# AdaLN sink-and-window attention with shared and routed mixture of experts

A Trainium2 kernel in raw Bass, and a series of changes to it. Each change is traced through the code, then its result is given.

Each engine runs its own program over `B` = 4 sequences of `TPB` = 8 tiles of 128 tokens, and semaphores whose targets are computed from `b` and `j` order them. PE computes the projections, the router logits and the shared expert; `down` leaves each tile's product in `bank[3][:, 0:D]`, and `rank` counts token positions per expert in columns `D` to `D + GROUP * NE` of the same bank. DVE adds each product into `xs` with `add_y`, and routes groups of four tiles with `chosen` and `placed`, which step `rt_ch` `RT_CH` = 11 times per group. Pool scatters the routed rows into `slots`. After the last group, DVE builds the table of expert tiles, raises `tables` to 2, and the engines run the experts in fours before each token's two expert rows are combined.

## The inputs

The reference program's inputs, by name, type and shape:

~~~text
L0_attn_x: float32 [4, 1024, 256]
L0_attn_Wq: float32 [256, 256]
L0_attn_Wk: float32 [256, 256]
L0_attn_Wv: float32 [256, 256]
L0_attn_Wo: float32 [256, 256]
L0_ffn_gate_w: float32 [16, 256]
L0_ffn_w_gate: float32 [16, 256, 128]
L0_ffn_w_up: float32 [16, 256, 128]
L0_ffn_w_down: float32 [16, 128, 256]
L0_ffn_ws_gate: float32 [256, 128]
L0_ffn_ws_up: float32 [256, 128]
L0_ffn_ws_down: float32 [128, 256]
L0_c: float32 [4, 256]
L0_wmod: float32 [256, 1536]
~~~

## The kernel

This version passes the check below. Parts that the changes do not touch are left out, as marked.

~~~python
from contextlib import ExitStack
import concourse.bass as bass
from concourse import mybir
ALU = mybir.AluOpType
ACT = mybir.ActivationFunctionType
AX = mybir.AxisListType
F32 = mybir.dt.float32
BF16 = mybir.dt.bfloat16
I32 = mybir.dt.int32
U32 = mybir.dt.uint32
ds = bass.ds
SP, PE = mybir.EngineType.SP, mybir.EngineType.PE
P = 128
MASKED = -1e30
EPS = 1e-5
SATURATED = 16.6355
UNROLL = 4
SPARE = 2 * UNROLL
def bass_adaln_attention_moe(nc, x, wq, wk, wv, wo, gate_w, w_gate, w_up, w_down, ws_gate, ws_up,
                             ws_down, cond, w_mod, out):
    B, T, D = x.shape
    NE, _, M = w_gate.shape
    H, SINKS, WINDOW = 16, 4, 128
    DH = D // H
    SCALE = DH ** -0.5
    TOPK, ROUTE_SCALE = 2, 2.5
    C = D // P
    CH = H // C
    HG = H // 4
    TPB = T // P
    TILES = B * TPB
    GROUP = 4
    GPB = TPB // GROUP
    CAP = B * T // P + 1
    MAX_TILES = (B * T * TOPK - NE) // P + NE
    MAX_TILES += -MAX_TILES % UNROLL
    MIN_TILES = B * T * TOPK // P
    TABLE = MAX_TILES + UNROLL
    ROWS = (NE * CAP + SPARE) * P
    NB = B * SINKS
    DA = DH + 1
    DX = D + 2
    PAD = 2.0 ** 20
    NR = NE + 2 * M
    assert WINDOW == P and D == 2 * P and M == P and H * SINKS == 64
    with ExitStack() as ctx:
        def sb(name, shape, dt=F32):
            return ctx.enter_context(nc.sbuf_tensor(name, shape, dt))
        def sem(name):
            return ctx.enter_context(nc.semaphore(name))
        slots = nc.dram_tensor("slots", (ROWS, DX), F32, kind="Internal").ap()
        ys = nc.dram_tensor("ys", (TOPK * B * T + TABLE * P, D), F32, kind="Internal").ap()
        mod_rows_out = nc.dram_tensor("mod_rows_out", (B, 4 * D), F32, kind="Internal").ap()
        bank = [ctx.enter_context(nc.psum_tensor(f"bank{i}", [P, 512], F32)) for i in range(8)]
        ident = sb("ident", [P, P])
        ident_b = sb("ident_b", [P, P], BF16)
        before_b = sb("before_b", [P, P], BF16)
        ones_b = sb("ones_b", [P, P], BF16)
        causal_b = sb("causal_b", [P, P], BF16)
        small_mask_b = sb("small_mask_b", [NB, B * H * SINKS], BF16)
# ... lines 61 to 94 left out
        GA, SB_, CB, GB = range(4)
        NORMED = slice(0, 2), slice(2, TPB - 1), slice(TPB - 1, TPB)
# ... lines 97 to 99 left out
        def norm_no(b, n):
            return norms.index(f"{n}{b}") + 1
        PT_BANK = 6, 6, 4, 6, 5
# ... lines 103 to 153 left out
        mask_b = sb("mask_b", [P, GROUP, NE], BF16)
        mask_sum = sb("mask_sum", [P, NE])
        counted_b = sb("counted_b", [P, 2, NE], BF16)
        place = sb("place", [P, GROUP, NE])
        at_place = sb("at_place", [P, TOPK, GROUP, NE])
        slot_f = sb("slot_f", [P, TOPK, GROUP])
        slot_i = sb("slot_i", [P, TOPK, TPB], I32)
        val_all = sb("val_all", [P, TOPK, TILES])
        e_neg = sb("e_neg", [P, TOPK * TILES])
        score = sb("score", [P, TOPK, TILES])
        total = sb("total", [P, TILES])
        w_tok = sb("w_tok", [P, TOPK * TILES])
        steps_no = sb("steps_no", [P, TABLE])
        row_no = sb("row_no", [P, CAP - 1])
        n_e = sb("n_e", [P, NE])
        over = sb("over", [P, NE, CAP - 1])
        nt_e = sb("nt_e", [P, NE])
        ones_row = sb("ones_row", [P, NE])
        end_e = sb("end_e", [P, NE])
        tile_e = sb("tile_e", [P, TABLE])
        jump = sb("jump", [1, NE])
        past = wmod_flat[:, 0:TABLE * NE].rearrange("p (t e) -> p t e", e=NE)
        past_jump = wmod_flat[0:1, TABLE * NE:2 * TABLE * NE].rearrange("p (t e) -> p t e", e=NE)
        past_rows = sb("past_rows", [1, TABLE])
        n_over = sb("n_over", [1, MAX_TILES // UNROLL])
        n_fours = sb("n_fours", [1, 1])
        tab = sb("tab", [1, 2 * TABLE], I32)
        misc = sb("misc", [1, NE + 1], I32)
        xt = p_flat[:, 0:UNROLL * DX].rearrange("p (k d) -> p k d", d=DX)
        pt_flat = pt_win[:].rearrange("p h n -> p (h n)")
        y_sb = pt_flat[:, 0:UNROLL * D].rearrange("p (k d) -> p k d", d=D)
        row_f = sb("row_f", [P, UNROLL])
        row_all = sb("row_all", [P, TABLE], I32)
        row_i = sb("row_i", [P, UNROLL], I32)
        QUAD = 4
        RING = NE * C * 2 * M // (QUAD * TOPK * D)
        got = w_gu[:].rearrange("p (t n d) -> p t n d", n=TOPK, d=D)
        names = """
        ld_cond ld_wmod ld_small ld_wqk ld_wv ld_ws ld_exp x_small pad_dmas
        const setup_t cond_ready mod_ps mod_rows mod_ready col_ps
        col_ready mod_out mod_in sm_gate_ps sm_gate_sb
        sm_veps sm_rs sm_xnr sm_chain sm_hr sm_proj sm_vps sm_kqr sm_vr sm_log sm_sub sm_exp sm_ptp sm_ptr
        sm_ops sm_or sm_otp sm_otr sm_out sm_done
        at_ch at_xn at_xnt at_h at_q at_k at_v at_qs at_ks at_vs at_log at_sub
        at_exp at_pt at_pts at_o at_on at_ot at_ots at_out at_x
        ln_ch ln_veps ln_rstd h_cent h_ready wsd_ready
        tr_ps tr_sb gu_ps tanh_ready act_ch act_ready aps_ready act_t_sb y_ps y_added lg_ready top_ch rt_ch masks rank_ps
        rank_read slots_ready
        cnt_ps tb tables row_copied waited_apart e_ready part_ready both_ready gated_ready out_ready saved
        """.split()
        S = {n: sem(n) for n in names}
# ... lines 205 to 211 left out
        def xcols(t):
            return xs[:, ds(t * D, D)]
        def mbc(b, kind, n=1):
            return mod_bc[:, ds(b * (4 * D) + kind * D, n * D)]
        class Chain:
            def __init__(self, eng, s, i=0, per=0, at=0):
                self.eng, self.s, self.i, self.per, self.n = eng, s, i, per, at
            def done(self, ins, alone=False):
                ins.then_inc(self.s, 1)
                self.n += 1
                wait = wait_apart if alone else type(self.eng).wait_ge
                wait(self.eng, self.s, self.i * self.per + self.n)
        def wait_apart(eng, s, value):
            eng.wait_ge(s, value)
            if not isinstance(value, int):
                eng.sem_inc(S["waited_apart"], 1)
        def pad_experts(eng, engine, first):
            rows = nc.values_load_multi_w_load_instructions(
                misc[0:1, first:first + NE // 2], (engine,), min_val=0, max_val=ROWS - P,
                skip_runtime_bounds_check_because="a count of at most all tokens, on its expert's first row")[1]
            for row in rows:
                eng.dma_start(slots[ds(row, P), :], pads[:]).then_inc(S["pad_dmas"], 16)
        def tile_count(eng):
            last4 = eng.value_load(misc[0:1, NE:NE + 1], min_val=MIN_TILES // UNROLL - 1,
                                   max_val=MAX_TILES // UNROLL - 1)
            return last4, eng.snap(last4 + 1)
        def table(engine, first, n, top):
            return nc.values_load_multi_w_load_instructions(
                tab[0:1, ds(first, n)], (engine,), min_val=0, max_val=top,
                skip_runtime_bounds_check_because="the experts' numbers and tiles are clamped where the table is made")[1]
# ... lines 242 to 292 left out
            def load(row, k):
                sp.dma_start(xt[:, k, :], slots[ds(row, P), :]).then_inc(xt_in[k], 16)
# ... lines 295 to 306 left out
            def load_rows(q):
                at = q % RING * QUAD
                sp.dma_start(got[:, at:at + QUAD, :, :],
                             ys[q * QUAD * TOPK * P:(q + 1) * QUAD * TOPK * P, :]
                             .rearrange("(t p n) d -> p t n d", t=QUAD, n=TOPK)).then_inc(got_in[q % RING], 16)
# ... lines 312 to 323 left out
        def _(pool):
# ... lines 325 to 357 left out
            c.done(pool.affine_select(out=before_b[:], in_=before_b[:], pattern=[[-1, P]], compare_op=ALU.is_ge,
                                      fill=1.0, base=0, channel_multiplier=1))
            c.done(pool.memset(ones_b[:], 1.0))
            c.done(pool.memset(v_aug[:], 1.0))
            c.done(pool.memset(counted_b[:], 0.0))
            c.done(pool.memset(pads[:], 0.0))
            c.done(pool.memset(pads[:, D:D + 1], PAD))
            c.done(pool.iota(token2[:], pattern=[[2 * P, TILES]], base=0, channel_multiplier=2,
                             allow_small_or_imprecise_dtypes=True))
            c.done(pool.iota(pad_row[:], pattern=[[P, TABLE]], base=TOPK * B * T, channel_multiplier=1,
                             allow_small_or_imprecise_dtypes=True))
            c.done(pool.memset(ones_row[:], 1.0))
            c.done(pool.iota(expert_no[:], pattern=[[1, NE]], base=0, channel_multiplier=0,
                             allow_small_or_imprecise_dtypes=True))
            c.done(pool.iota(expert_row[:], pattern=[[CAP * P, NE]], base=0, channel_multiplier=0,
                             allow_small_or_imprecise_dtypes=True))
            c.done(pool.iota(steps_no[:], pattern=[[1, TABLE]], base=0, channel_multiplier=0,
                             allow_small_or_imprecise_dtypes=True))
            c.done(pool.iota(row_no[:], pattern=[[P, CAP - 1]], base=0, channel_multiplier=0,
                             allow_small_or_imprecise_dtypes=True))
            assert c.n == N_CONST
            def rsqrt(b, n, r):
                pool.wait_ge(S["ln_veps"], norm_no(b, n))
                pool.tensor_tensor(rstd[:, r], veps[:, r], minus_half[:, r], ALU.pow).then_inc(S["ln_rstd"], 1)
# ... lines 382 to 394 left out
            for b in range(B):
                rsqrt(b, 1, NORMED[1])
                if b > 0:
                    pool.wait_ge(S["slots_ready"], b * GPB)
                    scatter(GROUP)
                    scatter(GROUP + 1)
                    pool.wait_ge(S["y_ps"], b * TPB)
                pool.tensor_tensor(wsd_gated[:], wsd_sb[:], mbc(b, GB), ALU.mult).then_inc(S["wsd_ready"], 1)
                if b > 0:
                    scatter(GROUP + 2)
                    scatter(GROUP + 3)
                pool.wait_ge(S["slots_ready"], b * GPB + 1)
                scatter(0)
                if b + 1 < B:
# ... lines 409 to 412 left out
                scatter(3)
            pool.wait_ge(S["slots_ready"], B * GPB)
            for j in range(GROUP, TPB):
                scatter(j)
# ... lines 417 to 438 left out
        def _(act):
# ... lines 440 to 444 left out
            act.wait_ge(S["ld_cond"], 16)
            act.activation(cond_act[:], cond_in[:], ACT.Silu).then_inc(S["cond_ready"], 1)
            act.wait_ge(S["setup_t"], 1)
            copy(cond_t[:].rearrange("p c b -> p (c b)"), bank[0][:, 0:C * B]).then_inc(S["cond_ready"], 1)
# ... lines 449 to 457 left out
            def tanh(b, j):
                act.wait_ge(S["gu_ps"], b * TPB + j)
                act.activation(sg[:, (j - 1) % UNROLL, :], bank[1][:, NE:NE + M], ACT.Tanh, scale=0.5)\
                    .then_inc(S["tanh_ready"], 1)
            def act_copy(b, j):
                act.wait_ge(S["aps_ready"], b * TPB + j - 1)
                copy(act_t[:, (j - 2) % UNROLL, :], bank[2][:, 0:P]).then_inc(S["act_t_sb"], 1)
            def h_copy(b, j):
                act.wait_ge(S["tr_ps"], b * TPB + j + 1)
                copy(ht[:, j % UNROLL, :, :].rearrange("p c n -> p (c n)"), bank[0][:, 0:D]).then_inc(S["tr_sb"], 1)
# ... lines 468 to 512 left out
                        second_keys(b, range(3, CH))
                        act.wait_ge(S["at_v"], b + 1)
                        copy(v_aug[:, :, 0:DH], bank[6][:, 0:D].rearrange("p (h s) -> p h s", s=DH))\
                            .then_inc(S["at_vs"], 1)
                    elif j == 1:
                        at_exp(b, 0)
                    elif j == 2:
                        at_exp(b, 1)
                        at_exp(b, 2)
                    elif j == 3:
                        at_exp(b, 3)
                        at_exp(b, 4)
                        at_probs(b, 2)
            tanh(B, 0)
            act_copy(B, 0)
            act_copy(B, 1)
            act.wait_ge(S["tables"], 1)
            pad_experts(act, mybir.EngineType.Activation, NE // 2)
            act.activation(e_neg[:], val_all[:].rearrange("p k t -> p (k t)"), ACT.Exp, scale=-1.0)\
                .then_inc(S["e_ready"], 1)
            act.wait_ge(S["tables"], 2)
            last4, fours = tile_count(act)
            def ex_h(k, n):
                act.wait_ge(ex_tr_ps[k], n)
                copy(ht[:, k, :, :].rearrange("p c n -> p (c n)"), bank[k % 2][:, 0:D]).then_inc(ex_ht[k], 1)
            def ex_s(k, n):
                act.wait_ge(ex_gu_ps[k], n)
                act.activation(sg[:, k, :], bank[2 + k % 2][:, 0:M], ACT.Silu).then_inc(ex_silu[k], 1)
            ex_h(0, 1)
            for k in range(UNROLL):
                ex_h((k + 1) % UNROLL, 1 if k < UNROLL - 1 else 2)
                ex_s(k, 1)
            with act.Fori(1, fours) as u:
                n = act.snap(u + 1)
                for k in range(UNROLL - 1):
                    ex_h(k + 1, n)
                    ex_s(k, n)
                ex_h(0, n + 1)
                ex_s(UNROLL - 1, n)
            for t in range(TILES):
                q, k = t // QUAD, t % (RING * QUAD)
# ... lines 554 to 557 left out
        def _(pe):
            mm = nc.tensor.matmul
            def transpose(o, i):
                n = i.shape[0]
                return nc.tensor.transpose(o, i, ident[0:n, 0:n])
# ... lines 563 to 574 left out
            for s in range(2 * C):
                for k in range(C):
                    last = mm(bank[2][:, s * B:(s + 1) * B], wmod_sb[:, k, s * P:(s + 1) * P], cond_t[:, k, :],
                              start=(k == 0), stop=(k == C - 1))
            last.then_inc(S["col_ps"], 1)
# ... lines 580 to 583 left out
            for n in (1, 2):
                for k in range(C):
                    last = mm(bank[4 + n][0:B, :], cond_t[:, k, :], wmod_sb[:, k, n * 2 * D:(n + 1) * 2 * D],
                              start=(k == 0), stop=(k == C - 1))
            last.then_inc(S["mod_ps"], 1)
# ... lines 589 to 593 left out
            for n, w in enumerate((wk_sb, wq_sb)):
                for c in range(C):
                    o = (n * C + c) * NB
                    for k in range(C):
                        last = mm(bank[1][:, o:o + NB], w[:, k, c * P:(c + 1) * P],
                                  sm_h[:, k, n, :, :].rearrange("p b i -> p (b i)"), start=(k == 0),
                                  stop=(k == C - 1))
# ... lines 601 to 603 left out
            for b in range(B):
                for k in range(C):
                    last = mm(bank[2 + b // 2][0:H * SINKS, (b % 2) * D:(b % 2 + 1) * D],
                              sm_hrep[:, (k * B + b) * H * SINKS:(k * B + b + 1) * H * SINKS], wv_sb[:, k, :],
                              start=(k == 0), stop=(k == C - 1))
            last.then_inc(S["sm_vps"], 1)
            pe.wait_ge(S["mod_ready"], 1)
            pe.wait_ge(S["const"], N_CONST)
            mm(bank[6][0:NB, 0:D], pick_rows[:], mod[:, 2 * D:3 * D], start=True, stop=True)\
                .then_inc(S["sm_gate_ps"], 1)
            pe.wait_ge(S["sm_kqr"], 1 + C)
            logits = bank[4][0:NB, 0:B * H * SINKS].rearrange("q (b h k) -> q b h k", b=B, h=H)
            mm(bank[4][0:NB, 0:B * H * SINKS], ident_b[0:NB, 0:NB], small_mask_b[:], start=True, stop=False,
               skip_group_check=True)
            for c in range(C):
                last = mm(logits.rearrange("q b (c i) k -> q c i b k", c=C)[:, c], sm_q_t[:, c, :],
                          sink_kt[:, c, :, :].rearrange("p i (b k) -> p i b k", b=B), start=False,
                          stop=(c == C - 1), skip_group_check=True)
            last.then_inc(S["sm_log"], 1)
            pe.wait_ge(S["sm_exp"], 1)
# ... lines 624 to 630 left out
            for b in range(B):
                last = mm(bank[6][0:NB, 0:H * DA], sm_pt[:, b, :], sink_v[:, b * H * DA:(b + 1) * H * DA],
                          start=(b == 0), stop=(b == B - 1))
            last.then_inc(S["sm_ops"], 1)
# ... lines 635 to 641 left out
            for k in range(C):
                last = mm(bank[7][0:NB, 0:D], sm_ot[:, k, :], wo_sb[:, k, :], start=(k == 0), stop=(k == C - 1))
            last.then_inc(S["sm_out"], 1)
            pe.wait_ge(S["ld_ws"], 48)
            def at_qkv(b):
                pe.wait_ge(S["at_h"], b * C + C)
                for w, c, o, s in ((wk_sb, 0, bank[5][:, 0:P], "at_k"), (wq_sb, 0, bank[4][:, 0:P], None),
                                   (wq_sb, 1, bank[4][:, P:2 * P], None), (wk_sb, 1, bank[4][:, 2 * P:3 * P], "at_q")):
                    for k in range(C):
                        last = mm(o, w[:, k, c * P:(c + 1) * P], at_ht[:, k, :], start=(k == 0), stop=(k == C - 1))
                    if s:
                        last.then_inc(S[s], 1)
                for k in range(C):
                    last = mm(bank[6][:, 0:D], at_ht[:, k, :], wv_sb[:, k, :], start=(k == 0), stop=(k == C - 1))
                last.then_inc(S["at_v"], 1)
            def at_sinks(b):
                pe.wait_ge(S["at_qs"], b * 2 + 1)
                for c in range(C):
                    last = mm(bank[7][:, c * CH * SINKS:(c + 1) * CH * SINKS], qt[:, c, :],
                              sink_kt[:, c, :, ds(b * SINKS, SINKS)], start=True, stop=True)
                last.then_inc(S["at_log"], 1)
            def at_logits(b, g):
# ... lines 664 to 666 left out
                if g == 0:
                    pe.wait_ge(S["at_ks"], b + 1)
                    pe.wait_ge(S["at_qs"], b * 2 + 2)
                mm(o, ident_b[:], causal_b[:].unsqueeze(1).to_broadcast([P, 4, P]), start=True, stop=False,
                   skip_group_check=True)
                c, i = divmod(4 * g, CH)
                mm(o, qt[:, c, :], kt_bd[:, c, i:i + 4, :].rearrange("p i n -> p (i n)"), start=False, stop=True,
                   skip_group_check=True).then_inc(S["at_log"], 1)
            def at_probs_t(b, g):
                (wait_apart if g == HG else type(pe).wait_ge)(pe, S["at_exp"], b * (HG + 1) + g + 1)
# ... lines 677 to 685 left out
            def at_values(b):
                wait_apart(pe, S["at_pts"], b * (HG + 1) + HG + 1)
                mm(bank[7][:, 0:H * DA], pt_sink[:], sink_v[:, ds(b * (H * DA), H * DA)], start=True, stop=False,
                   skip_group_check=True)
                for h in range(H):
                    last = mm(bank[7][:, h * DA:(h + 1) * DA], pt_win[:, h, :], v_aug[:, h, :], start=False,
                              stop=(h == H - 1), skip_group_check=True)
                last.then_inc(S["at_o"], 1)
            def at_out_t(b):
# ... lines 695 to 699 left out
            def at_project(b):
                pe.wait_ge(S["at_ots"], b + 1)
                for k in range(C):
                    last = mm(bank[5][:, 0:D], o_t[:, k, :], wo_sb[:, k, :], start=(k == 0), stop=(k == C - 1))
                last.then_inc(S["at_out"], 1)
            def tr(b, j):
# ... lines 706 to 709 left out
            def gate_up(b, j, first=False):
# ... lines 711 to 714 left out
                for k in range(C):
                    last = mm(bank[1][:, 0:NR], ht[:, (j - 1) % UNROLL, k, :], w_route[:, k, :],
                              start=(k == 0), stop=(k == C - 1))
                last.then_inc(S["gu_ps"], 1)
            def act_tr(b, j, first=False):
                pe.wait_ge(S["act_ready"], b * TPB + j - 1)
                if not first or j >= 3:
                    pe.wait_ge(S["act_t_sb"], b * TPB + j - 2)
                transpose(bank[2][:, 0:P], act_sb[:, (j - 2) % UNROLL, :]).then_inc(S["aps_ready"], 1)
            def down(b, j, first=False):
                pe.wait_ge(S["act_t_sb"], b * TPB + j - 2)
                if j == 3:
                    pe.wait_ge(S["wsd_ready"], b + 1)
                if not first or j >= 4:
                    pe.wait_ge(S["y_added"], b * TPB + j - 3)
                if j == 2 or j == GROUP + 2:
                    pe.wait_ge(S["rank_read"], b * GPB + j // GROUP)
                mm(bank[3][:, 0:D], act_t[:, (j - 3) % UNROLL, :], wsd_gated[:], start=True, stop=True)\
                    .then_inc(S["y_ps"], 1)
            def rank(b, j):
                g = 1 if j == 1 else 0
                pe.wait_ge(S["masks"], b * GPB + 1 - g)
                pe.wait_ge(S["y_added"], b * TPB + j - 3)
                o = bank[3][:, D:D + GROUP * NE]
                mm(o, ones_b[:], counted_b[:, g, :].unsqueeze(1).to_broadcast([P, GROUP, NE]), start=True,
                   stop=False, skip_group_check=True)
                last = mm(o, before_b[:], mask_b[:].rearrange("p t e -> p (t e)"), start=False, stop=False,
                          skip_group_check=True)
                for i in range(GROUP - 1):
                    last = mm(bank[3][:, D + (i + 1) * NE:D + GROUP * NE], ones_b[:],
                              mask_b[:, i:i + 1, :].to_broadcast([P, GROUP - 1 - i, NE]), start=False,
                              stop=(i == GROUP - 2), skip_group_check=True)
                last.then_inc(S["rank_ps"], 1)
            for b in range(B):
# ... lines 749 to 770 left out
                    if before or j >= 2:
                        act_tr(b, j, b == 0)
                    if (before and j == 1) or j == GROUP + 1:
                        rank(b, j)
                    if j == 5:
                        at_project(b)
                    elif j == TPB - 1 and b + 1 < B:
                        at_tr(b + 1)
                    tr(b, j)
                    if before or j >= 3:
                        down(b, j, b == 0)
                    if j == 3:
                        at_probs_t(b, 2)
                    elif j == 4:
                        at_values(b)
            gate_up(B, 0)
            act_tr(B, 0)
            down(B, 0)
            act_tr(B, 1)
            rank(B, 1)
            down(B, 1)
            down(B, 2)
            pe.wait_ge(S["rank_read"], B * GPB)
            pe.wait_ge(S["rt_ch"], RT_CH * GPB * B)
            mm(bank[0][:, 0:NE], ones_b[:], counted_b[:, 0, :], start=True, stop=True).then_inc(S["cnt_ps"], 1)
            pe.wait_ge(S["tables"], 2)
            pe.wait_ge(S["ld_exp"], 16 * (2 * C + 1))
            last4, fours = tile_count(pe)
            def ex_tr(k, n):
                pe.wait_ge(xt_in[k], n * 16)
                for c in range(C):
                    last = transpose(bank[k % 2][:, c * P:(c + 1) * P], xt[:, k, c * P:(c + 1) * P])
                last.then_inc(ex_tr_ps[k], 1)
            def ex_gu(k, e, n):
                pe.wait_ge(ex_ht[k], n)
                for c in range(C):
                    last = mm(bank[2 + k % 2][:, 0:2 * M], ht[:, k, c, :], w_gu[:, ds(e + c * NE * 2 * M, 2 * M)],
                              start=(c == 0), stop=(c == C - 1))
                last.then_inc(ex_gu_ps[k], 1)
            def ex_at(k, n):
                pe.wait_ge(ex_act_sb[k], n)
                transpose(bank[4 + k % 2][:, 0:P], act_sb[:, k, :]).then_inc(ex_at_ps[k], 1)
            def ex_dn(k, e, n):
                pe.wait_ge(ex_at_sb[k], n)
                mm(bank[6 + k % 2][:, 0:D], act_t[:, k, :], w_dn[:, ds(e, D)], start=True, stop=True)\
                    .then_inc(ex_y_ps[k], 1)
            e = table(PE, 0, UNROLL, (NE - 1) * 2 * M)
# ... lines 818 to 838 left out
        def _(dve):
# ... lines 840 to 842 left out
            def at_norm(b, at):
                at.done(v.bn_stats(at_stats[:], xcols(b * TPB + TPB - 1)), alone=True)
                at.done(v.bn_aggr(at_mv[:], at_stats[:]))
                v.tensor_scalar(at_rs[:, 0:1], at_mv[:, 1:2], EPS, None, ALU.add).then_inc(S["ln_veps"], 1)
            def at_xn(b):
                dve.wait_ge(S["ln_rstd"], norm_no(b, "a"))
                v.tensor_scalar(at_xn_sb[:], xcols(b * TPB + TPB - 1), at_mv[:, 0:1], at_rs[:, 1:2], ALU.subtract,
                                ALU.mult).then_inc(S["at_xn"], 1)
# ... lines 851 to 856 left out
            def at_keys(b):
                dve.wait_ge(S["at_k"], b + 1)
                v.tensor_tensor(kt_bd[:, 0, :, :], bank[5][:, 0:P].unsqueeze(1).to_broadcast([P, CH, P]),
                                own_rows[:].unsqueeze(2).to_broadcast([P, CH, P]), ALU.mult).then_inc(S["at_ks"], 1)
            def at_sink_max(b, at):
                dve.wait_ge(S["at_log"], b * (HG + 1) + 1)
                at.done(v.tensor_reduce(m_sink[:], ls, AX.X, ALU.max))
# ... lines 864 to 869 left out
            def at_sinks_less_max(b):
                v.tensor_tensor(p_sink[:], ls, m_all[:].unsqueeze(2).to_broadcast([P, H, SINKS]), ALU.subtract)\
                    .then_inc(S["at_sub"], 1)
# ... lines 873 to 883 left out
            def norm_stats(b, n, ln):
                r = range(TPB)[NORMED[n]]
                for j in r:
                    v.bn_stats(st[:, j, :], xcols(b * TPB + j)).then_inc(S["ln_ch"], 1)
                    ln.n += 1
                dve.wait_ge(S["ln_ch"], ln.n)
                for j in r:
                    v.bn_aggr(mv[:, j, :], st[:, j, :]).then_inc(S["ln_ch"], 1)
                    ln.n += 1
                dve.wait_ge(S["ln_ch"], ln.n)
                v.tensor_scalar(veps[:, NORMED[n]], mv[:, NORMED[n], 1], EPS, None, ALU.add)\
                    .then_inc(S["ln_veps"], 1)
            def h_tile(b, j, first):
                dve.wait_ge(S["ln_rstd"], norm_no(b, 0 if j < 2 else 1 if j < TPB - 1 else 2))
                v.scalar_tensor_tensor(centred[:, j % 2, :], xcols(b * TPB + j), mv[:, j, 0:1], mbc(b, CB),
                                       ALU.subtract, ALU.mult).then_inc(S["h_cent"], 1)
                if not first:
                    dve.wait_ge(scattered[j // 2], b * (2 * 16 * TOPK))
                wait_apart(dve, S["h_cent"], b * TPB + j + 1)
                v.scalar_tensor_tensor(h_sb[:, j, 0:D], centred[:, j % 2, :], rstd[:, j:j + 1], mbc(b, SB_),
                                       ALU.mult, ALU.add).then_inc(S["h_ready"], 1)
            def activation(b, j):
                k = (j - 1) % TPB
                dve.wait_ge(S["tanh_ready"], b * TPB + j)
                v.scalar_tensor_tensor(act_sb[:, k % UNROLL, :], sg[:, k % UNROLL, :], 1.0, bank[1][:, NE + M:NR],
                                       ALU.add, ALU.mult).then_inc(S["act_ch"], 1)
                v.tensor_scalar(logit[:, k, :], bank[1][:, 0:NE], SATURATED, None, ALU.min)\
                    .then_inc(S["lg_ready"], 1)
                wait_apart(dve, S["act_ch"], b * TPB + j)
                v.scalar_tensor_tensor(act_sb[:, k % UNROLL, :], bank[1][:, NE:NE + M], 0.5,
                                       act_sb[:, k % UNROLL, :], ALU.mult, ALU.mult).then_inc(S["act_ready"], 1)
                wait_apart(dve, S["lg_ready"], b * TPB + j)
                v.max(top_v[:, k, :], logit[:, k, :]).then_inc(S["top_ch"], 1)
                wait_apart(dve, S["top_ch"], b * (2 * TPB) + 2 * j - 1)
                v.max_index(top_i[:, k, :], top_v[:, k, :], logit[:, k, :]).then_inc(S["top_ch"], 1)
            def add_y(b, j):
                dve.wait_ge(S["y_ps"], b * TPB + j - 2)
                x = xcols(b * TPB + j - 3)
                v.tensor_tensor(x, x, bank[3][:, 0:D], ALU.add).then_inc(S["y_added"], 1)
            def chosen(b, j):
                first = b * TPB + j - GROUP
                g = 1 if j == 0 else 0
                r = slice(g * GROUP, (g + 1) * GROUP)
                rt = Chain(dve, S["rt_ch"], b, GPB * RT_CH, -g * RT_CH)
                dve.wait_ge(S["top_ch"], b * (2 * TPB) + 2 * j)
                v.tensor_copy(val_all[:, :, ds(first, GROUP)], top_v[:, r, 0:TOPK].rearrange("p t k -> p k t"))\
                    .then_inc(S["rt_ch"], 1)
                rt.n += 1
                rt.done(v.tensor_copy(top_if[:], top_i[:, r, 0:TOPK]))
                for n in range(TOPK):
                    rt.done(v.tensor_tensor(hot[:, n, :, :], expert_no[:].unsqueeze(1).to_broadcast([P, GROUP, NE]),
                                            top_if[:, :, n:n + 1].to_broadcast([P, GROUP, NE]), ALU.is_equal))
                for col, src in ((D, token2[:, ds(first, GROUP)]), (D + 1, top_if[:, :, 0])):
                    v.tensor_copy(h_sb[:, r, col], src).then_inc(S["rt_ch"], 1)
                    rt.n += 1
                v.tensor_tensor(mask_b[:], hot[:, 0, :, :], hot[:, 1, :, :], ALU.add).then_inc(S["masks"], 1)
                dve.wait_ge(S["masks"], b * GPB + 1 - g)
                rt.done(v.tensor_reduce(mask_sum[:], mask_b[:].rearrange("p t e -> p e t"), AX.X, ALU.add))
                return rt
            def placed(b, j, rt):
                g = 1 if j == 1 else 0
                dve.wait_ge(S["rank_ps"], b * GPB + 1 - g)
                wait_apart(dve, S["y_ps"], b * TPB + j - 2)
                v.tensor_tensor(place[:], bank[3][:, D:D + GROUP * NE].rearrange("p (t e) -> p t e", e=NE),
                                expert_row[:].unsqueeze(1).to_broadcast([P, GROUP, NE]), ALU.add)\
                    .then_inc(S["rank_read"], 1)
                rt.done(v.tensor_tensor(counted_b[:, 1 - g, :], counted_b[:, g, :], mask_sum[:], ALU.add))
                dve.wait_ge(S["rank_read"], b * GPB + 1 - g)
                for n in range(TOPK):
                    rt.done(v.tensor_tensor(at_place[:, n, :, :], place[:], hot[:, n, :, :], ALU.mult))
                rt.done(v.tensor_reduce(slot_f[:], at_place[:], AX.X, ALU.add))
                r = slice(g * GROUP, (g + 1) * GROUP)
                v.tensor_copy(slot_i[:, :, r], slot_f[:]).then_inc(S["slots_ready"], 1)
            dve.wait_ge(S["ld_small"], 48 * B)
            ch = Chain(dve, S["sm_chain"])
            ch.done(v.bn_stats(sm_stats[:], sm_in))
            ch.done(v.bn_aggr(sm_mv[:], sm_stats[:]))
            v.tensor_scalar(sm_rstd[:, 0:1], sm_mv[:, 1:2], EPS, None, ALU.add).then_inc(S["sm_veps"], 1)
            dve.wait_ge(S["sm_rs"], 1)
            v.tensor_scalar(sm_xn, sm_in, sm_mv[:, 0:1], sm_rstd[:, 1:2], ALU.subtract, ALU.mult)\
                .then_inc(S["sm_xnr"], 1)
            dve.wait_ge(S["col_ps"], 1)
            v.tensor_copy(mod_col[:, 0:C * B], bank[2][:, 0:C * B]).then_inc(S["col_ready"], 1)
            v.tensor_scalar(mod_col[:, C * B:2 * C * B], bank[2][:, C * B:2 * C * B], 1.0, None, ALU.add)\
                .then_inc(S["col_ready"], 1)
            dve.wait_ge(S["col_ready"], 2)
            dve.wait_ge(S["setup_t"], 2)
# ... lines 971 to 1042 left out
            for b in range(B):
                first = b == 0
                h_tile(b, 0, first)
                if not first:
                    add_y(b - 1, 7)
                    activation(b, 0)
                at_keys(b)
                if not first:
                    rt = chosen(b, 0)
                h_tile(b, 1, first)
                if not first:
                    add_y(b, 0)
                else:
                    dve.wait_ge(S["x_small"], 16 * B)
# ... lines 1057 to 1061 left out
                if not first:
                    placed(b, 1, rt)
                    add_y(b, 1)
                at_less_max(b, 1, at)
                activation(b, 2)
                at_less_max(b, 2, at)
                h_tile(b, 3, first)
                if not first:
                    add_y(b, 2)
                activation(b, 3)
                at_less_max(b, 3, at)
                at_sinks_less_max(b)
                h_tile(b, 4, first)
                add_y(b, 3)
                activation(b, 4)
                rt = chosen(b, 4)
                h_tile(b, 5, first)
                add_y(b, 4)
                at_normalise(b, at)
                activation(b, 5)
                h_tile(b, 6, first)
                at_add(b, at)
                placed(b, 5, rt)
                add_y(b, 5)
                activation(b, 6)
                if b + 1 < B:
                    dve.wait_ge(ld_x[b + 1], 16)
                    at_norm(b + 1, at)
                    norm_stats(b + 1, 0, ln)
                dve.wait_ge(S["at_x"], b + 1)
                norm_stats(b, 2, ln)
                if b + 1 < B:
                    at_xn(b + 1)
                h_tile(b, 7, first)
                add_y(b, 6)
                if b + 1 < B:
                    at_modulate(b + 1)
                activation(b, 7)
                if b + 1 < B:
                    norm_stats(b + 1, 1, ln)
            add_y(B - 1, 7)
            activation(B, 0)
            add_y(B, 0)
            rt = chosen(B, 0)
            placed(B, 1, rt)
            add_y(B, 1)
            add_y(B, 2)
            dve.wait_ge(S["cnt_ps"], 1)
            dve.wait_ge(S["slots_ready"], B * GPB)
            tb = Chain(dve, S["tb"])
            tb.done(v.tensor_copy(n_e[:], bank[0][:, 0:NE]))
            v.tensor_tensor(misc[:, 0:NE], n_e[0:1, :], expert_row[0:1, :], ALU.add).then_inc(S["tables"], 1)
            tb.done(v.tensor_tensor(over[:], n_e[:].unsqueeze(2).to_broadcast([P, NE, CAP - 1]),
                                    row_no[:].unsqueeze(1).to_broadcast([P, NE, CAP - 1]), ALU.is_gt))
            tb.done(v.tensor_reduce(nt_e[:], over[:], AX.X, ALU.add))
            tb.done(v.tensor_tensor_scan(end_e[:], ones_row[:], nt_e[:], 0.0, ALU.mult, ALU.add))
            tb.done(v.tensor_scalar(jump[:], nt_e[0:1, :], -float(P), float(CAP * P), ALU.mult, ALU.add))
            tb.done(v.tensor_tensor(past, steps_no[:].unsqueeze(2).to_broadcast([P, TABLE, NE]),
                                    end_e[:].unsqueeze(1).to_broadcast([P, TABLE, NE]), ALU.is_ge))
            tb.done(v.tensor_tensor(past_jump, past[0:1, :, :], jump[:].unsqueeze(1).to_broadcast([1, TABLE, NE]),
                                    ALU.mult))
            tb.done(v.tensor_reduce(past_rows[:], past_jump, AX.X, ALU.add))
            tb.done(v.tensor_reduce(tile_e[:], past, AX.X, ALU.add))
            tb.done(v.tensor_tensor(n_over[:], end_e[0:1, NE - 1:NE].to_broadcast([1, MAX_TILES // UNROLL]),
                                    steps_no[0:1, 0:MAX_TILES:UNROLL], ALU.is_gt))
            tb.done(v.tensor_scalar(tile_e[:], tile_e[:], float(NE - 1), None, ALU.min))
            tb.done(v.tensor_reduce(n_fours[:], n_over[:], AX.X, ALU.add))
            tb.done(v.tensor_scalar(tab[:, 0:TABLE], tile_e[0:1, :], float(2 * M), None, ALU.mult))
            tb.done(v.scalar_tensor_tensor(tab[:, TABLE:2 * TABLE], steps_no[0:1, :], float(P), past_rows[:], ALU.mult,
                                           ALU.add))
            v.tensor_scalar(misc[:, NE:NE + 1], n_fours[:], -1.0, None, ALU.add).then_inc(S["tables"], 1)
            dve.wait_ge(S["e_ready"], 1)
            sc = score[:].rearrange("p k t -> p (k t)")
            tb.done(v.tensor_scalar(e_neg[:], e_neg[:], 1.0, None, ALU.add))
            tb.done(v.reciprocal(sc, e_neg[:]))
            tb.done(v.tensor_tensor(total[:], score[:, 0, :], score[:, 1, :], ALU.add))
            tb.done(v.tensor_scalar(total[:], total[:], 1e-20, None, ALU.add))
            tb.done(v.reciprocal(total[:], total[:]))
            for n in range(TOPK):
                tb.done(v.scalar_tensor_tensor(w_tok[:, n * TILES:(n + 1) * TILES], score[:, n, :], ROUTE_SCALE,
                                              total[:], ALU.mult, ALU.mult))
            dve.wait_ge(S["tables"], 2)
            last4, fours = tile_count(dve)
            def ex_act(k, n):
                dve.wait_ge(ex_silu[k], n)
                v.tensor_tensor(act_sb[:, k, :], bank[2 + k % 2][:, M:2 * M], sg[:, k, :], ALU.mult)\
                    .then_inc(ex_act_sb[k], 1)
            def ex_at(k, n):
                dve.wait_ge(ex_at_ps[k], n)
                v.tensor_copy(act_t[:, k, :], bank[4 + k % 2][:, 0:P]).then_inc(ex_at_sb[k], 1)
            def ex_y(k, n, stored):
                dve.wait_ge(ex_y_ps[k], n)
# ... lines 1154 to 1171 left out
            with dve.Fori(2, fours) as u:
                n = dve.snap(u + 1)
                for k in range(UNROLL):
                    rows(u * UNROLL + k, k, n)
                    ex_act(k, n)
                    ex_at((k - 1) % UNROLL, n if k >= 1 else u)
                    ex_y((k - 2) % UNROLL, n if k >= 2 else u, u if k >= 2 else u - 1)
            ex_at(UNROLL - 1, fours)
            ex_y(UNROLL - 2, fours, last4)
            ex_y(UNROLL - 1, fours, last4)
            for t in range(TILES):
                k = t % (RING * QUAD)
                dve.wait_ge(S["part_ready"], t + 1)
                v.scalar_tensor_tensor(got[:, k, 1, :], got[:, k, 1, :], w_tok[:, t + TILES:t + TILES + 1],
                                       got[:, k, 0, :], ALU.mult, ALU.add).then_inc(S["both_ready"], 1)
                dve.wait_ge(S["both_ready"], t + 1)
                v.tensor_tensor(got[:, k, 0, :], got[:, k, 1, :], mbc(t // TPB, GB), ALU.mult)\
                    .then_inc(S["gated_ready"], 1)
N_CONST = 31
RT_CH = 11
_INS = ["L0_attn_x", "L0_attn_Wq", "L0_attn_Wk", "L0_attn_Wv", "L0_attn_Wo", "L0_ffn_gate_w", "L0_ffn_w_gate",
        "L0_ffn_w_up", "L0_ffn_w_down", "L0_ffn_ws_gate", "L0_ffn_ws_up", "L0_ffn_ws_down", "L0_c", "L0_wmod"]
_OUTS = [((4, 1024, 256), "float32")]
def kernel(**inputs):
    import numpy as _np
    import concourse.bacc as _bacc
    from concourse import mybir as _mybir
    from concourse.bass_utils import run_bass_kernel_spmd as _run
    nc = _bacc.Bacc("TRN2", target_bir_lowering=False, num_devices=1)
    arrays, args = {}, []
    for name in _INS:
        a = _np.ascontiguousarray(inputs[name])
        arrays[f"in_{name}_dram"] = a
        args.append(nc.dram_tensor(f"in_{name}_dram", a.shape, _mybir.dt.from_np(a.dtype), kind="ExternalInput").ap())
    for i, (shape, dtype) in enumerate(_OUTS):
        dt = _mybir.dt.from_np(_np.dtype(dtype))
        args.append(nc.dram_tensor(f"out_{i}_dram", shape, dt, kind="ExternalOutput").ap())
    bass_adaln_attention_moe(nc, *args)
    r = _run(nc, [arrays], core_ids=[0])
    got = tuple(r.results[0][f"out_{i}_dram"] for i in range(len(_OUTS)))
    return got[0]
~~~

## The check

Each version is built for the chip and then run in the instruction-level simulator with its race detector on. The run must end, and the outputs must be finite and agree with the reference within bounds. A version can fail by a data race (a PSUM bank conflict among them), a semaphore race, a deadlock, NaN or inf, wrong values, a read of memory that it has not written, or a refusal by the build. The simulator fills memory that was never written with NaN and refuses most reads of bytes that still belong to an earlier tile.

## Change 1, to the kernel above

~~~diff
--- before.py
+++ after.py
@@ -177,6 +177,7 @@
         past_rows = sb("past_rows", [1, TABLE])
         n_over = sb("n_over", [1, MAX_TILES // UNROLL])
         n_fours = sb("n_fours", [1, 1])
+        silu_first = sb("silu_first", [1, 1])
         tab = sb("tab", [1, 2 * TABLE], I32)
         misc = sb("misc", [1, NE + 1], I32)
         xt = p_flat[:, 0:UNROLL * DX].rearrange("p (k d) -> p k d", d=DX)
@@ -530,6 +531,7 @@
             pad_experts(act, mybir.EngineType.Activation, NE // 2)
             act.activation(e_neg[:], val_all[:].rearrange("p k t -> p (k t)"), ACT.Exp, scale=-1.0)\
                 .then_inc(S["e_ready"], 1)
+            act.activation(silu_first[:], ones_row[0:1, 0:1], ACT.Silu)
             act.wait_ge(S["tables"], 2)
             last4, fours = tile_count(act)
             def ex_h(k, n):
@@ -789,10 +791,9 @@
             act_tr(B, 1)
             rank(B, 1)
             down(B, 1)
+            pe.wait_ge(S["rt_ch"], RT_CH * GPB * B - AFTER_COUNTED)
+            mm(bank[0][:, 0:NE], ones_b[:], counted_b[:, 0, :], start=True, stop=True).then_inc(S["cnt_ps"], 1)
             down(B, 2)
-            pe.wait_ge(S["rank_read"], B * GPB)
-            pe.wait_ge(S["rt_ch"], RT_CH * GPB * B)
-            mm(bank[0][:, 0:NE], ones_b[:], counted_b[:, 0, :], start=True, stop=True).then_inc(S["cnt_ps"], 1)
             pe.wait_ge(S["tables"], 2)
             pe.wait_ge(S["ld_exp"], 16 * (2 * C + 1))
             last4, fours = tile_count(pe)
@@ -942,12 +943,12 @@
                 return rt
             def placed(b, j, rt):
                 g = 1 if j == 1 else 0
+                rt.done(v.tensor_tensor(counted_b[:, 1 - g, :], counted_b[:, g, :], mask_sum[:], ALU.add))
                 dve.wait_ge(S["rank_ps"], b * GPB + 1 - g)
                 wait_apart(dve, S["y_ps"], b * TPB + j - 2)
                 v.tensor_tensor(place[:], bank[3][:, D:D + GROUP * NE].rearrange("p (t e) -> p t e", e=NE),
                                 expert_row[:].unsqueeze(1).to_broadcast([P, GROUP, NE]), ALU.add)\
                     .then_inc(S["rank_read"], 1)
-                rt.done(v.tensor_tensor(counted_b[:, 1 - g, :], counted_b[:, g, :], mask_sum[:], ALU.add))
                 dve.wait_ge(S["rank_read"], b * GPB + 1 - g)
                 for n in range(TOPK):
                     rt.done(v.tensor_tensor(at_place[:, n, :, :], place[:], hot[:, n, :, :], ALU.mult))
@@ -1104,13 +1105,12 @@
             add_y(B, 0)
             rt = chosen(B, 0)
             placed(B, 1, rt)
-            add_y(B, 1)
-            add_y(B, 2)
             dve.wait_ge(S["cnt_ps"], 1)
             dve.wait_ge(S["slots_ready"], B * GPB)
             tb = Chain(dve, S["tb"])
             tb.done(v.tensor_copy(n_e[:], bank[0][:, 0:NE]))
             v.tensor_tensor(misc[:, 0:NE], n_e[0:1, :], expert_row[0:1, :], ALU.add).then_inc(S["tables"], 1)
+            add_y(B, 1)
             tb.done(v.tensor_tensor(over[:], n_e[:].unsqueeze(2).to_broadcast([P, NE, CAP - 1]),
                                     row_no[:].unsqueeze(1).to_broadcast([P, NE, CAP - 1]), ALU.is_gt))
             tb.done(v.tensor_reduce(nt_e[:], over[:], AX.X, ALU.add))
@@ -1130,6 +1130,7 @@
             tb.done(v.scalar_tensor_tensor(tab[:, TABLE:2 * TABLE], steps_no[0:1, :], float(P), past_rows[:], ALU.mult,
                                            ALU.add))
             v.tensor_scalar(misc[:, NE:NE + 1], n_fours[:], -1.0, None, ALU.add).then_inc(S["tables"], 1)
+            add_y(B, 2)
             dve.wait_ge(S["e_ready"], 1)
             sc = score[:].rearrange("p k t -> p (k t)")
             tb.done(v.tensor_scalar(e_neg[:], e_neg[:], 1.0, None, ALU.add))
@@ -1189,6 +1190,7 @@
                     .then_inc(S["gated_ready"], 1)
 N_CONST = 31
 RT_CH = 11
+AFTER_COUNTED = 3
 _INS = ["L0_attn_x", "L0_attn_Wq", "L0_attn_Wk", "L0_attn_Wv", "L0_attn_Wo", "L0_ffn_gate_w", "L0_ffn_w_gate",
         "L0_ffn_w_up", "L0_ffn_w_down", "L0_ffn_ws_gate", "L0_ffn_ws_up", "L0_ffn_ws_down", "L0_c", "L0_wmod"]
 _OUTS = [((4, 1024, 256), "float32")]
~~~

The change moves the count matmul before `down(B, 2)`, the `counted_b` update to the start of `placed`, and the last two `add_y` calls into the table code, and adds a Silu into `silu_first`. Two things are to be checked: whether the lowered `rt_ch` wait covers the last write of `counted_b`, and whether `add_y(B, 2)` finishes reading `bank[3]` before an expert matmul writes it.

`chosen` steps `rt_ch` seven times, and `placed` now begins with the `counted_b` update as step eight; the two products into `at_place` and the sum into `slot_f` are nine to eleven. The last group starts from 4 * 22 - 11 = 77, so its write of `counted_b[:, 0, :]` is step 85. PE waits for `RT_CH * GPB * B - AFTER_COUNTED` = 88 - 3 = 85. That wait covers the write.

`add_y(B, 2)` now follows the `misc` write that raises `tables` to 2. It waits for `y_ps` at 32, reads `bank[3][:, 0:D]` and takes `y_added` to 32. PE has finished `down(B, 2)`, whose own wait was for 31, and goes on when `tables` is 2. That value stands for DVE work up to the `misc` write and no further.

For `k` = 1, `ex_gu` writes `bank[2 + k % 2]`, which is `bank[3]`. It waits for `ex_ht[1]`, which ACT raises in `ex_h(1, 1)`, ahead of `ex_s(0, 1)`; that call waits for PE's `ex_tr_ps`, and ACT's last wait on DVE was for `tables`. The expert write and DVE's read share the bank on all partitions without an order: a data race.

Verdict: it fails with a data race.

Result: the version failed with a data race.

~~~text
PsumBankConflict: PSUM bank conflict (core 0): PE WRITE(bank3) and the earlier DVE READ(bank3) both use PSUM bank 3, partitions 0-31, and nothing orders them: the earlier instruction is DVE instruction #601 and engine PE is only synchronized with DVE instructions through #600. Two engines may not access one 2048-byte PSUM bank within the same 32-partition quadrant at the same time, reads included and whether or not their bytes overlap (here partitions 0-127 on DVE and 0-127 on PE): the bank is one single-ported RAM per partition and the hardware does not arbitrate. On trn2 the NEFF runs to completion and NRT reports TRAINIUM_NC_ERROR_TYPE_PSUM_COLLISION (NRT_EXEC_COMPLETED_WITH_ERR, code 1004), a colliding read can return corrupted data and a colliding Activation or DVE write is mostly dropped; measured for every pairing of a PE write, an Activation read or write and a DVE read or write in one block, clean across quadrants and across banks. Order the two with a semaphore wait, or put them on different banks. (neuron-cc's scheduler fences such pairs, in a pass concourse does not run; Tile serializes the accesses to each PSUM bank.)
[cut]
~~~

## Change 2, to the kernel above

~~~diff
--- before.py
+++ after.py
@@ -177,6 +177,7 @@
         past_rows = sb("past_rows", [1, TABLE])
         n_over = sb("n_over", [1, MAX_TILES // UNROLL])
         n_fours = sb("n_fours", [1, 1])
+        silu_first = sb("silu_first", [1, 1])
         tab = sb("tab", [1, 2 * TABLE], I32)
         misc = sb("misc", [1, NE + 1], I32)
         xt = p_flat[:, 0:UNROLL * DX].rearrange("p (k d) -> p k d", d=DX)
@@ -530,6 +531,7 @@
             pad_experts(act, mybir.EngineType.Activation, NE // 2)
             act.activation(e_neg[:], val_all[:].rearrange("p k t -> p (k t)"), ACT.Exp, scale=-1.0)\
                 .then_inc(S["e_ready"], 1)
+            act.activation(silu_first[:], ones_row[0:1, 0:1], ACT.Silu)
             act.wait_ge(S["tables"], 2)
             last4, fours = tile_count(act)
             def ex_h(k, n):
@@ -789,10 +791,9 @@
             act_tr(B, 1)
             rank(B, 1)
             down(B, 1)
+            pe.wait_ge(S["rt_ch"], RT_CH * GPB * B - AFTER_COUNTED)
+            mm(bank[0][:, 0:NE], ones_b[:], counted_b[:, 0, :], start=True, stop=True).then_inc(S["cnt_ps"], 1)
             down(B, 2)
-            pe.wait_ge(S["rank_read"], B * GPB)
-            pe.wait_ge(S["rt_ch"], RT_CH * GPB * B)
-            mm(bank[0][:, 0:NE], ones_b[:], counted_b[:, 0, :], start=True, stop=True).then_inc(S["cnt_ps"], 1)
             pe.wait_ge(S["tables"], 2)
             pe.wait_ge(S["ld_exp"], 16 * (2 * C + 1))
             last4, fours = tile_count(pe)
@@ -942,12 +943,12 @@
                 return rt
             def placed(b, j, rt):
                 g = 1 if j == 1 else 0
+                rt.done(v.tensor_tensor(counted_b[:, 1 - g, :], counted_b[:, g, :], mask_sum[:], ALU.add))
                 dve.wait_ge(S["rank_ps"], b * GPB + 1 - g)
                 wait_apart(dve, S["y_ps"], b * TPB + j - 2)
                 v.tensor_tensor(place[:], bank[3][:, D:D + GROUP * NE].rearrange("p (t e) -> p t e", e=NE),
                                 expert_row[:].unsqueeze(1).to_broadcast([P, GROUP, NE]), ALU.add)\
                     .then_inc(S["rank_read"], 1)
-                rt.done(v.tensor_tensor(counted_b[:, 1 - g, :], counted_b[:, g, :], mask_sum[:], ALU.add))
                 dve.wait_ge(S["rank_read"], b * GPB + 1 - g)
                 for n in range(TOPK):
                     rt.done(v.tensor_tensor(at_place[:, n, :, :], place[:], hot[:, n, :, :], ALU.mult))
@@ -1104,13 +1105,12 @@
             add_y(B, 0)
             rt = chosen(B, 0)
             placed(B, 1, rt)
-            add_y(B, 1)
-            add_y(B, 2)
             dve.wait_ge(S["cnt_ps"], 1)
             dve.wait_ge(S["slots_ready"], B * GPB)
             tb = Chain(dve, S["tb"])
             tb.done(v.tensor_copy(n_e[:], bank[0][:, 0:NE]))
             v.tensor_tensor(misc[:, 0:NE], n_e[0:1, :], expert_row[0:1, :], ALU.add).then_inc(S["tables"], 1)
+            add_y(B, 1)
             tb.done(v.tensor_tensor(over[:], n_e[:].unsqueeze(2).to_broadcast([P, NE, CAP - 1]),
                                     row_no[:].unsqueeze(1).to_broadcast([P, NE, CAP - 1]), ALU.is_gt))
             tb.done(v.tensor_reduce(nt_e[:], over[:], AX.X, ALU.add))
@@ -1129,6 +1129,7 @@
             tb.done(v.tensor_scalar(tab[:, 0:TABLE], tile_e[0:1, :], float(2 * M), None, ALU.mult))
             tb.done(v.scalar_tensor_tensor(tab[:, TABLE:2 * TABLE], steps_no[0:1, :], float(P), past_rows[:], ALU.mult,
                                            ALU.add))
+            add_y(B, 2)
             v.tensor_scalar(misc[:, NE:NE + 1], n_fours[:], -1.0, None, ALU.add).then_inc(S["tables"], 1)
             dve.wait_ge(S["e_ready"], 1)
             sc = score[:].rearrange("p k t -> p (k t)")
@@ -1189,6 +1190,7 @@
                     .then_inc(S["gated_ready"], 1)
 N_CONST = 31
 RT_CH = 11
+AFTER_COUNTED = 3
 _INS = ["L0_attn_x", "L0_attn_Wq", "L0_attn_Wk", "L0_attn_Wv", "L0_attn_Wo", "L0_ffn_gate_w", "L0_ffn_w_gate",
         "L0_ffn_w_up", "L0_ffn_w_down", "L0_ffn_ws_gate", "L0_ffn_ws_up", "L0_ffn_ws_down", "L0_c", "L0_wmod"]
 _OUTS = [((4, 1024, 256), "float32")]
~~~

The change moves the count matmul before `down(B, 2)`, the `counted_b` update first in `placed`, and the last two `add_y` calls between table steps, and adds a Silu into `silu_first`. Two things are to be checked: whether `add_y(B, 2)` finishes reading `bank[3]` before an expert matmul writes it, and whether the lowered `rt_ch` wait covers the last write of `counted_b`.

`add_y(B, 2)` waits for `y_ps` at 32, reads `bank[3][:, 0:D]`, and is issued just before the `misc` write that raises `tables` to 2. The Trainium skill's PSUM page calls VectorE's queue a strict FIFO, so the read goes through ahead of that write. PE passes `pe.wait_ge(S["tables"], 2)` before `ex_gu` with `k` = 1 writes `bank[3]`. The read comes first.

No circle closes. PE issues the count matmul on `rt_ch`, so DVE gets `cnt_ps` and reaches `add_y(B, 1)`, the 31st step of `y_added`. `down(B, 2)` needs that 31 and `rank_read` at 8, which `placed(B, 1, rt)` gave, and it takes `y_ps` to 32.

The last group's chain starts at 77; seven steps in `chosen` and the update at the head of `placed` make 85 = 88 - 3. So the count matmul reads a finished `counted_b[:, 0, :]`. The early update writes the half that the previous group's `rank` read, and the previous `placed` had waited for that `rank_ps`. `silu_first` reads `ones_row` after `tables` 1, which follows PE's wait on `const`.

Verdict: it passes the check.

Result: the version passed the check.

## Change 3, on top of change 2

~~~diff
--- before.py
+++ after.py
@@ -949,6 +949,7 @@
                 v.tensor_tensor(place[:], bank[3][:, D:D + GROUP * NE].rearrange("p (t e) -> p t e", e=NE),
                                 expert_row[:].unsqueeze(1).to_broadcast([P, GROUP, NE]), ALU.add)\
                     .then_inc(S["rank_read"], 1)
+                rt.done(v.tensor_tensor(counted_b[:, 1 - g, :], counted_b[:, g, :], mask_sum[:], ALU.add))
                 dve.wait_ge(S["rank_read"], b * GPB + 1 - g)
                 for n in range(TOPK):
                     rt.done(v.tensor_tensor(at_place[:, n, :, :], place[:], hot[:, n, :, :], ALU.mult))
~~~

The change inserts a `counted_b` update into `placed` after the write of `place`, and keeps the one at the start of `placed`. Two things are to be checked: whether the steps that raise `rt_ch` per group agree with `RT_CH` and `AFTER_COUNTED`, and whether no write of `counted_b` is unordered with a matmul that reads it.

`chosen` steps `rt_ch` seven times. `placed` now steps it five times: two `counted_b` updates, two products and one sum. A group makes 12 steps, while each chain's start is computed with `RT_CH` = 11. The first group, from 0, waits on its own running count and is consistent, and it leaves `rt_ch` at 12.

The second group is `chosen(1, 0)`, whose chain starts from 22 - 11 = 11. The copy into `val_all` is counted as 12 but takes the semaphore to 13. The copy into `top_if` is counted as 13, and its `rt.done` waits for 13, a value already there before that copy lands. The `is_equal` into `hot` then reads `top_if`. The Trainium skill's VectorE page says that the DRAIN does not make a same-engine read-after-write safe, and here neither a wait that covers the copy nor an explicit drain stands between the two, so this is a data race.

On `counted_b`, the repeated update writes the same sum. PE's wait for 88 - 3 = 85, however, equals 7 * 12 + 1, the last group's `val_all` copy, so the count matmul is unordered with the final updates. That belongs to the eighth group; the `top_if` read is met in the second.

Verdict: it fails with a data race.

Result: the version failed with a data race.

~~~text
RaceCondition: Single-core race (core 0)
READ(top_if) without proper synchronization with prior op WRITE(top_if) which is DVE instruction #188, but this READ is only synchronized with DVE instructions through #187.
Prior Instruction I-2896 : DVE TensorCopy out=[dt.float32@top_if_set:[[8, 128], [1, 8]]] in=[dt.uint32@top_i_set+32:[[64, 128], [8, 4], [1, 2]]]  update:S[rt_ch]++1
Current Instruction I-2898 : DVE TensorTensor wait:S[rt_ch]>=13 out=[dt.float32@hot_set:[[128, 128], [1, 64]]] in=[dt.float32@expert_no_set:[[16, 128], [0, 4], [1, 16]], dt.float32@top_if_set:[[8, 128], [2, 4], [0, 16]]] op=AluOpType.is_equal  update:S[rt_ch]++1
~~~

## Change 4, on top of change 2

~~~diff
--- before.py
+++ after.py
@@ -1129,7 +1129,6 @@
             tb.done(v.tensor_scalar(tab[:, 0:TABLE], tile_e[0:1, :], float(2 * M), None, ALU.mult))
             tb.done(v.scalar_tensor_tensor(tab[:, TABLE:2 * TABLE], steps_no[0:1, :], float(P), past_rows[:], ALU.mult,
                                            ALU.add))
-            add_y(B, 2)
             v.tensor_scalar(misc[:, NE:NE + 1], n_fours[:], -1.0, None, ALU.add).then_inc(S["tables"], 1)
             dve.wait_ge(S["e_ready"], 1)
             sc = score[:].rearrange("p k t -> p (k t)")
~~~

The change removes the call of `add_y(B, 2)` that stands before the write of `misc` raising `tables` to 2. Two things are to be checked: whether the last tile of `xs` takes its product from `bank[3]` before it is used for the output, and whether `y_added` reaches every value that is waited for.

The index that `add_y` uses is `b * TPB + j - 3`. After the loop, `add_y(B - 1, 7)` takes 28, and `add_y(B, 0)` and `add_y(B, 1)` take 29 and 30. Index 31 comes from `add_y(B, 2)`, and the version it starts from holds that call once. The diff deletes it.

`down(B, 2)` still runs and leaves the product of tile 31 in `bank[3][:, 0:D]`, with `y_ps` at 32. DVE now goes straight to the `misc` write and raises `tables` to 2. PE then runs the experts, and `ex_gu` for `k` = 1 writes `bank[3]` with `start=(c == 0)`, over that product. Both writes are PE's own, so no second engine is involved. Tile 31 keeps its value without the shared expert's product.

On `y_added`, `rank(B, 1)` asks for 30 and `down(B, 2)` for 31. `add_y(B, 1)` makes the 31st step, so both waits are met, and the final count is 31. Nothing is parked for want of the 32nd. The run ends with the last tile of the last sequence wrong.

Verdict: it gives wrong values.

Result: the version gave wrong values.

~~~text
output 0 (4, 1024, 256): relative error 8.197e-02 (under 2e-2 is asked for); farthest at (3, 946, 159): -1.2884541749954224 for 8.92325496673584
~~~

## Change 5, on top of change 2

~~~diff
--- before.py
+++ after.py
@@ -177,7 +177,6 @@
         past_rows = sb("past_rows", [1, TABLE])
         n_over = sb("n_over", [1, MAX_TILES // UNROLL])
         n_fours = sb("n_fours", [1, 1])
-        silu_first = sb("silu_first", [1, 1])
         tab = sb("tab", [1, 2 * TABLE], I32)
         misc = sb("misc", [1, NE + 1], I32)
         xt = p_flat[:, 0:UNROLL * DX].rearrange("p (k d) -> p k d", d=DX)
@@ -531,7 +530,6 @@
             pad_experts(act, mybir.EngineType.Activation, NE // 2)
             act.activation(e_neg[:], val_all[:].rearrange("p k t -> p (k t)"), ACT.Exp, scale=-1.0)\
                 .then_inc(S["e_ready"], 1)
-            act.activation(silu_first[:], ones_row[0:1, 0:1], ACT.Silu)
             act.wait_ge(S["tables"], 2)
             last4, fours = tile_count(act)
             def ex_h(k, n):
@@ -949,6 +947,7 @@
                 v.tensor_tensor(place[:], bank[3][:, D:D + GROUP * NE].rearrange("p (t e) -> p t e", e=NE),
                                 expert_row[:].unsqueeze(1).to_broadcast([P, GROUP, NE]), ALU.add)\
                     .then_inc(S["rank_read"], 1)
+                rt.done(v.tensor_tensor(counted_b[:, 1 - g, :], counted_b[:, g, :], mask_sum[:], ALU.add))
                 dve.wait_ge(S["rank_read"], b * GPB + 1 - g)
                 for n in range(TOPK):
                     rt.done(v.tensor_tensor(at_place[:, n, :, :], place[:], hot[:, n, :, :], ALU.mult))
@@ -1105,12 +1104,13 @@
             add_y(B, 0)
             rt = chosen(B, 0)
             placed(B, 1, rt)
+            add_y(B, 1)
+            add_y(B, 2)
             dve.wait_ge(S["cnt_ps"], 1)
             dve.wait_ge(S["slots_ready"], B * GPB)
             tb = Chain(dve, S["tb"])
             tb.done(v.tensor_copy(n_e[:], bank[0][:, 0:NE]))
             v.tensor_tensor(misc[:, 0:NE], n_e[0:1, :], expert_row[0:1, :], ALU.add).then_inc(S["tables"], 1)
-            add_y(B, 1)
             tb.done(v.tensor_tensor(over[:], n_e[:].unsqueeze(2).to_broadcast([P, NE, CAP - 1]),
                                     row_no[:].unsqueeze(1).to_broadcast([P, NE, CAP - 1]), ALU.is_gt))
             tb.done(v.tensor_reduce(nt_e[:], over[:], AX.X, ALU.add))
~~~

The change removes the Silu into `silu_first`, inserts a second `counted_b` update in `placed`, moves `add_y(B, 1)` before the `cnt_ps` wait, and adds `add_y(B, 2)` there, keeping the later one. Two things are to be checked: whether `rt_ch` steps per group agree with `RT_CH` and `AFTER_COUNTED`, and whether each tile of `xs` takes its product from `bank[3]` exactly once.

With the second `counted_b` update, `placed` makes five `rt.done` steps, and with seven in `chosen` a group raises `rt_ch` by 12. Chains start from multiples of `RT_CH` = 11. The first group ends at 12. `chosen(1, 0)` starts from 22 - 11 = 11: its `val_all` copy brings the semaphore to 13, and its `top_if` copy is followed by a wait for 13. That wait is met by the `val_all` copy, so the `is_equal` into `hot` reads `top_if` with nothing that shows the copy has landed. This is a data race on DVE itself.

PE's wait is off as well: its 85 is 7 * 12 + 1, ahead of the last group's updates of `counted_b`.

On `xs`, `add_y(B, 1)` runs once, for tile 30. `add_y(B, 2)` now runs twice, before the `cnt_ps` wait and before the last `misc` write, while `bank[3]` still holds the 32nd product, so tile 31 would take it twice. Those two faults lie in and after the eighth group. The unordered read of `top_if` is in the second, and it is met first.

Verdict: it fails with a data race.

Result: the version failed with a data race.

~~~text
RaceCondition: Single-core race (core 0)
READ(top_if) without proper synchronization with prior op WRITE(top_if) which is DVE instruction #188, but this READ is only synchronized with DVE instructions through #187.
Prior Instruction I-2895 : DVE TensorCopy out=[dt.float32@top_if_set:[[8, 128], [1, 8]]] in=[dt.uint32@top_i_set+32:[[64, 128], [8, 4], [1, 2]]]  update:S[rt_ch]++1
Current Instruction I-2897 : DVE TensorTensor wait:S[rt_ch]>=13 out=[dt.float32@hot_set:[[128, 128], [1, 64]]] in=[dt.float32@expert_no_set:[[16, 128], [0, 4], [1, 16]], dt.float32@top_if_set:[[8, 128], [2, 4], [0, 16]]] op=AluOpType.is_equal  update:S[rt_ch]++1
~~~

## Change 6, on top of change 2

~~~diff
--- before.py
+++ after.py
@@ -1105,6 +1105,8 @@
             add_y(B, 0)
             rt = chosen(B, 0)
             placed(B, 1, rt)
+            add_y(B, 1)
+            add_y(B, 2)
             dve.wait_ge(S["cnt_ps"], 1)
             dve.wait_ge(S["slots_ready"], B * GPB)
             tb = Chain(dve, S["tb"])
~~~

The change inserts calls of `add_y(B, 1)` and `add_y(B, 2)` before the wait on `cnt_ps`, and keeps the calls of both that stand in the table code. Two things are to be checked: whether every wait on `y_added` still stands for the additions it needs, and whether each of the last two tiles of `xs` takes its own product from `bank[3]` exactly once.

`rank(B, 1)` waits for `y_added` at 30 and `down(B, 2)` at 31. The inserted `add_y(B, 1)` makes the 31st step, after reading `bank[3]` with `y_ps` at 31, so `down(B, 2)` overwrites a product already taken. PE's count matmul needs `rt_ch` at 85, which `placed(B, 1, rt)` has given. So `down(B, 2)` runs, takes `y_ps` to 32, and the inserted `add_y(B, 2)` passes. Every wait stands for its additions, and no engine is parked.

After those two calls, tiles 30 and 31 each hold their own product. The two kept calls in the table code follow, and they make steps 33 and 34. PE is held at `pe.wait_ge(S["tables"], 2)`, so `bank[3][:, 0:D]` still holds the product of `down(B, 2)`.

The kept `add_y(B, 1)` asks for `y_ps` at 31, finds 32, and adds tile 31's product into `xcols(30)`. The kept `add_y(B, 2)` adds the same product into `xcols(31)` a second time. Both tiles carry one product too many, and the output is wrong there.

Verdict: it gives wrong values.

Result: the version gave wrong values.

~~~text
output 0 (4, 1024, 256): relative error 1.159e-01 (under 2e-2 is asked for); farthest at (3, 818, 159): 5.166497230529785 for -5.045207500457764
~~~
